# A change to a kernel

A Trainium2 kernel in Tile for eight cores. Each change is traced through the code before it is run; then its result is given, and at the end why.

## The inputs

From the reference program:

~~~python
kernel_name = 'mk_hybrid_d1_jaxref_r8_c53c1b'
~~~

The reference program's inputs, by name, type and shape, before any split over the cores:

~~~text
L0_attn_a_input_tensor: bfloat16 [8, 256, 128]
L0_attn_a_qkv_weight: bfloat16 [384, 128]
L0_attn_a_qkv_bias: bfloat16 [384]
L0_attn_a_out_weight: bfloat16 [128, 128]
L0_attn_a_out_bias: bfloat16 [128]
L0_attn_b_Wkqv: bfloat16 [16, 128, 264]
L0_attn_b_bkqv: bfloat16 [16, 264]
L0_attn_b_Wp: bfloat16 [128, 128]
L0_attn_b_bp: bfloat16 [128]
L0_ffn_router_w: bfloat16 [8, 128]
L0_ffn_router_b: bfloat16 [8]
L0_ffn_gate_w: bfloat16 [8, 512, 128]
L0_ffn_up_w: bfloat16 [8, 512, 128]
L0_ffn_down_w: bfloat16 [8, 128, 512]
~~~

## The kernel

This version passes the check below. Lines that stand in the diff are not repeated here, as marked.

~~~python
import math
from concourse import mybir
# ... lines 3 to 35 stand in the diff
                            pattern=[[1, 128]], channel_multiplier=-1)
def loads(nc, k, ins):
    sb = k.const
    xs = sb.tile([128, 2, 128], BF, name="xs")
    nc.sync.dma_start(out=xs[:], in_=ins["L0_attn_a_input_tensor"][0].rearrange("(t p) d -> p t d", t=2))
    k.xs = [xs[:, t] for t in range(2)]
    k.wqn = sb.tile([128, 3, 128], BF, name="wqn")
    nc.scalar.dma_start(out=k.wqn[:], in_=ins["L0_attn_a_qkv_weight"].rearrange("(a p) d -> p a d", p=128))
    k.row = sb.tile([1, 776], BF, name="row")
    nc.scalar.dma_start(out=k.row[0:1, 0:384], in_=ins["L0_attn_a_qkv_bias"][:].unsqueeze(0))
    nc.scalar.preload_act_table(AF.Exp)
    k.won = sb.tile([128, 128], BF, name="won")
    nc.sync.dma_start(out=k.won[:], in_=ins["L0_attn_a_out_weight"][:, :])
    k.rwn = sb.tile([8, 128], BF, name="rwn")
    nc.sync.dma_start(out=k.rwn[:], in_=ins["L0_ffn_router_w"][:, :])
    k.bqn = sb.tile([16, 128], BF, name="bqn")
    nc.sync.dma_start(out=k.bqn[:], in_=ins["L0_attn_b_bkqv"][:, 128:256])
    k.gT = sb.tile([128, 1, 4096], BF, name="gT")
    nc.sync.dma_start_transpose(out=k.gT[:], in_=ins["L0_ffn_gate_w"].rearrange("e f h -> (e f) h"))
    nc.sync.dma_start(out=k.row[0:1, 384:512], in_=ins["L0_attn_a_out_bias"][:].unsqueeze(0))
    nc.sync.dma_start(out=k.row[0:1, 640:648], in_=ins["L0_ffn_router_b"][:].unsqueeze(0))
    k.kqT = sb.tile([128, 2, 2048], BF, name="kqT")
    nc.sync.dma_start_transpose(out=k.kqT[:], in_=ins["L0_attn_b_Wkqv"].rearrange("h d e -> (h d) e")[:, 0:256])
    k.uT = sb.tile([128, 1, 4096], BF, name="uT")
    nc.sync.dma_start_transpose(out=k.uT[:], in_=ins["L0_ffn_up_w"].rearrange("e f h -> (e f) h"))
    k.dT = sb.tile([128, 4, 1024], BF, name="dT")
    nc.sync.dma_start_transpose(out=k.dT[:], in_=ins["L0_ffn_down_w"].rearrange("e h f -> (e h) f"))
    k.wvb = sb.tile([128, 16, 8], BF, name="wvb")
    nc.sync.dma_start(out=k.wvb[:], in_=ins["L0_attn_b_Wkqv"][:, :, 256:264].rearrange("h d e -> d h e"))
    k.wp = sb.tile([128, 128], BF, name="wp")
    nc.sync.dma_start(out=k.wp[:], in_=ins["L0_attn_b_Wp"][:, :])
# ... lines 67 to 364 stand in the diff
                for t in range(2):
                    cc.wait_inc(cc.sems[t], 16, acquire=[every[t][:]])
                    nc.sync.dma_start(out=out[:, t * 128:(t + 1) * 128, :].rearrange("r p d -> p r d"), in_=every[t][:])
~~~

## The check

Each version is built for the chip and then run in the instruction-level simulator with its race detector on. The run must end, and the outputs must be finite and agree with the reference within bounds. A version can fail by a data race, a semaphore race, a deadlock, NaN or inf, wrong values, a read of memory that it has not written, or a refusal by the build. The simulator fills memory that was never written with NaN and refuses most reads of bytes that still belong to an earlier tile. Tile gives a tile its slot at its first write; tiles of one tag take their slots in the order in which the code first writes them, while other ready work may be reordered; a deadlock over slots is found when the kernel is built.

## Change 1, to the kernel above

~~~diff
--- before.py
+++ after.py
@@ -3,33 +3,174 @@
 import concourse.bass as bass
 AF = mybir.ActivationFunctionType
 ALU = mybir.AluOpType
-AX = mybir.AxisListType
 BF = mybir.dt.bfloat16
 F32 = mybir.dt.float32
+U32 = mybir.dt.uint32
 C8 = ("core_a", "core_b", "hbm")
 EPS = 1e-5
-H = 16
 def input_shard_spec():
     return {"L0_attn_a_input_tensor": (C8, None, None)}
 class K:
     pass
+class Bank:
+    def __init__(self, cls):
+        self.cls, self.users, self.bank, self.t = cls, [], None, None
+    def f(self, n=512):
+        return self.t[:, 0:n]
+    def b(self, n=1024):
+        return self.t[:].bitcast(BF)[:, 0:n]
+class Op:
+    __slots__ = ("alts", "preds", "succ", "prio", "bias", "banks", "new", "start", "end", "eng", "idx", "fn", "up", "nm")
+LAT = {"PE": 196, "ACT": 165, "DVE": 165, "POOL": 165, "IN": 0}
+OWN = {"PE": 64, "ACT": 120, "DVE": 90, "POOL": 90, "IN": 0}
+GAP = {"PE": 0, "ACT": 10, "DVE": 55, "POOL": 60, "IN": 0}
+BANKS = {"sc": (0, 1, 2, 3), "misc": (4, 5), "acc": (6, 7)}
+class Sched:
+    def __init__(self):
+        self.ops, self.lastw, self.readers, self.bias = [], {}, {}, 0
+    def op(self, alts, R, W, after=(), nm=""):
+        o = Op()
+        o.alts, o.bias, o.banks, o.new, o.idx, o.nm = alts, self.bias, [], [], len(self.ops), nm
+        preds = set(after)
+        for k in R:
+            assert k in self.lastw, k
+            preds.add(self.lastw[k])
+            self.readers.setdefault(k, []).append(o)
+        for k in W:
+            if k in self.lastw:
+                preds.add(self.lastw[k])
+            preds.update(self.readers.get(k, ()))
+            self.lastw[k], self.readers[k] = o, []
+        preds.discard(o)
+        for k in list(R) + list(W):
+            v = k if isinstance(k, Bank) else k[0] if isinstance(k, tuple) and isinstance(k[0], Bank) else None
+            if v is not None and v not in o.banks:
+                o.banks.append(v)
+                if not v.users:
+                    o.new.append(v)
+                v.users.append(o)
+        o.preds = sorted(preds, key=lambda p: p.idx)
+        self.ops.append(o)
+        return o
+    def given(self, t, *W):
+        return self.op({"IN": (t, None)}, (), W)
+    def pe(self, cost, R, W, fn, **kw):
+        return self.op({"PE": (cost, fn)}, R, W, **kw)
+    def act(self, cost, R, W, fn, **kw):
+        return self.op({"ACT": (cost, fn)}, R, W, **kw)
+    def dve(self, cost, R, W, fn, **kw):
+        return self.op({"DVE": (cost, fn)}, R, W, **kw)
+    def pool(self, cost, R, W, fn, **kw):
+        return self.op({"POOL": (cost, fn)}, R, W, **kw)
+    def solve(self):
+        ops = self.ops
+        for o in ops:
+            o.succ = []
+        for o in ops:
+            for p in o.preds:
+                p.succ.append(o)
+        for o in reversed(ops):
+            c = min(a[0] for a in o.alts.values())
+            o.up = c + max([s.up + 200 for s in o.succ], default=0)
+            o.prio = o.up + o.bias
+        for o in ops:
+            o.start = None
+        free = dict.fromkeys(LAT, 0)
+        bank_free = [0] * 8
+        holder = [None] * 8
+        left = {o: len(o.preds) for o in ops}
+        ready = [o for o in ops if not o.preds]
+        order = []
+        def avail(v, eng):
+            best = None
+            for b in BANKS[v.cls]:
+                h = holder[b]
+                if h is None:
+                    t = 0
+                elif all(u.start is not None for u in h.users):
+                    t = max(u.end + (OWN if u.eng == eng else LAT)[u.eng] for u in h.users)
+                else:
+                    continue
+                if best is None or t < best[0]:
+                    best = (t, b)
+            return best
+        while ready:
+            cand = []
+            for o in ready:
+                for eng, (cost, _) in o.alts.items():
+                    if eng == "IN":
+                        cand.append((0, eng, o, cost, []))
+                        continue
+                    t = free[eng]
+                    for p in o.preds:
+                        t = max(t, p.end + (OWN if p.eng == eng else LAT)[p.eng])
+                    slots = []
+                    for v in o.new:
+                        a = avail(v, eng)
+                        if a is None:
+                            t = None
+                            break
+                        t = max(t, a[0])
+                        slots.append((v, a[1]))
+                    if t is not None:
+                        cand.append((t, eng, o, cost, slots))
+            assert cand, ("stuck", [o.nm for o in ready])
+            m = {}
+            for c in cand:
+                m[c[1]] = min(m.get(c[1], 1e18), c[0])
+            eng = min(m, key=lambda e: (m[e], e))
+            t, eng, o, cost, slots = max((c for c in cand if c[1] == eng and c[0] <= m[eng] + 80),
+                                         key=lambda c: (c[2].prio, -c[2].idx))
+            o.start, o.end, o.eng, o.fn = t, t + cost, eng, o.alts[eng][1]
+            if eng != "IN":
+                free[eng] = t + cost + GAP[eng]
+            for v, b in slots:
+                v.bank, holder[b] = b, v
+            order.append(o)
+            ready.remove(o)
+            for s in o.succ:
+                left[s] -= 1
+                if not left[s]:
+                    ready.append(s)
+        assert len(order) == len(ops)
+        self.order = sorted(order, key=lambda o: (o.start, o.idx))
+        return max(o.end for o in ops)
+    def emit(self, banks):
+        for o in self.order:
+            for v in o.new:
+                v.t = banks[v.bank]
+            if o.fn:
+                o.fn()
 def consts(nc, k):
     sb = k.const
     k.idb = sb.tile([128, 128], BF, name="idb")
     nc.gpsimd.memset(k.idb[:], 1.0)
     nc.gpsimd.affine_select(out=k.idb[:], in_=k.idb[:], compare_op=ALU.is_equal, fill=0.0, base=0,
                             pattern=[[-1, 128]], channel_multiplier=1)
+    k.wrm = sb.tile([128, 512], BF, name="wrm")
+    nc.vector.memset(k.wrm[:], 0.5)
     k.half = sb.tile([128, 2], F32, name="half")
     nc.gpsimd.memset(k.half[:], -0.5)
     k.wqk = sb.tile([128, 2, 16, 32], BF, name="wqk")
-    nc.vector.memset(k.wqk[:].rearrange("p a h j -> p (a h j)").bitcast(mybir.dt.uint32), 0)
+    nc.vector.memset(k.wqk[:].rearrange("p a h j -> p (a h j)").bitcast(U32), 0)
+    k.bqp = sb.tile([1, 16, 32], BF, name="bqp")
+    nc.vector.memset(k.bqp[:], 0.0)
+    k.ones = sb.tile([1, 128], BF, name="ones")
+    nc.vector.memset(k.ones[:], 1.0)
+    k.va = []
+    for n in range(4):
+        v = sb.tile([128, 16, 9], BF, name="va%d" % n)
+        nc.vector.memset(v[:, :, 8:9], 1.0)
+        k.va.append(v)
+def consts2(nc, k):
+    sb = k.const
     k.idf = sb.tile([128, 128], F32, name="idf")
     nc.gpsimd.tensor_copy(k.idf[:], k.idb[:])
-    k.ones = sb.tile([1, 128], BF, name="ones")
-    nc.gpsimd.memset(k.ones[:], 1.0)
-    k.iota8 = sb.tile([128, 8], F32, name="iota8")
+    k.idh = sb.tile([128, 128], BF, name="idh")
+    nc.gpsimd.tensor_scalar(k.idh[:], k.idb[:], 0.5, None, ALU.mult)
+    k.iota = sb.tile([128, 2, 8], U32, name="iota")
     for e in range(8):
-        nc.gpsimd.memset(k.iota8[:, e:e + 1], float(e))
+        nc.gpsimd.memset(k.iota[:, :, e:e + 1], e)
     k.cmask = sb.tile([128, 128], BF, name="cmask")
     nc.gpsimd.memset(k.cmask[:], 1.0)
     nc.gpsimd.affine_select(out=k.cmask[:], in_=k.cmask[:], compare_op=ALU.is_ge, fill=0.0, base=0,
@@ -67,298 +208,371 @@
     nc.sync.dma_start(out=k.row[0:1, 512:640], in_=ins["L0_attn_b_bp"][:].unsqueeze(0))
     nc.sync.dma_start(out=k.row[0:1, 648:776].rearrange("p (h e) -> p h e", h=16),
                       in_=ins["L0_attn_b_bkqv"][:, 256:264].unsqueeze(0))
-def prep(nc, k):
-    sb, ps = k.const, k.ps_misc
-    pt = ps.tile([128, 1024], BF, name="pt", tag="misc")
-    for a in range(3):
-        nc.tensor.transpose(pt[:, a * 128:(a + 1) * 128], k.wqn[:, a], k.idb[:])
-    nc.vector.tensor_copy(k.wqk[:, :, :, 0:8], pt[:, 0:256].rearrange("p (a h j) -> p a h j", a=2, j=8))
-    k.wv = sb.tile([128, 128], BF, name="wv")
-    nc.scalar.copy(k.wv[:], pt[:, 256:384])
-    k.bqp = sb.tile([1, 16, 32], BF, name="bqp")
-    nc.gpsimd.memset(k.bqp[:], 0.0)
-    nc.gpsimd.tensor_copy(k.bqp[:, :, 0:8], k.row[0:1, 0:128].rearrange("p (h j) -> p h j", j=8))
-    pb = ps.tile([128, 512], F32, name="pb", tag="misc")
-    for g in range(4):
-        nc.tensor.matmul(pb[:, g:g + 1], lhsT=k.bqp[0:1, 4 * g:4 * g + 4, :].rearrange("p a b -> p (a b)"),
-                         rhs=k.ones[0:1, 0:1], start=True, stop=True)
-    k.bq = sb.tile([128, 4], F32, name="bq")
-    nc.vector.tensor_copy(k.bq[:], pb[:, 0:4])
-def prep_late(nc, k):
-    sb, ps = k.const, k.ps_misc
-    pt = ps.tile([128, 1024], BF, name="pt2", tag="misc")
-    nc.tensor.transpose(pt[:, 0:128], k.won[:], k.idb[:])
-    nc.tensor.transpose(pt[:, 128:136], k.rwn[:], k.idb[0:8, 0:8])
-    nc.tensor.transpose(pt[:, 136:152], k.bqn[:], k.idb[0:16, 0:16])
-    k.late = sb.tile([128, 152], BF, name="late")
-    nc.vector.tensor_copy(k.late[:], pt[:, 0:152])
-    k.woT, k.rwT, k.bqbT = k.late[:, 0:128], k.late[:, 128:136], k.late[:, 136:152]
-def prep_b(nc, k):
-    sb = k.const
-    k.M = sb.tile([128, 16, 128], BF, name="M")
-    for r in range(4):
-        pm = k.ps_sc.tile([128, 512], F32, name="pm", tag="sc")
-        for j in range(4):
-            h = 4 * r + j
-            nc.tensor.matmul(pm[:, j * 128:(j + 1) * 128], lhsT=k.kqT[:, 1, h * 128:(h + 1) * 128],
-                             rhs=k.kqT[:, 0, h * 128:(h + 1) * 128], start=True, stop=True)
-        nc.scalar.copy(k.M[:, 4 * r:4 * r + 4].rearrange("p a b -> p (a b)"), pm[:])
-    pc = k.ps_sc.tile([128, 512], F32, name="pc", tag="sc")
-    for h in range(16):
-        nc.tensor.matmul(pc[:, h:h + 1], lhsT=k.kqT[:, 0, h * 128:(h + 1) * 128], rhs=k.bqbT[:, h:h + 1],
-                         start=True, stop=True)
-    k.cb = sb.tile([128, 16], BF, name="cb")
-    nc.scalar.copy(k.cb[:], pc[:, 0:16])
-def ln_T(nc, k, x, nm, lo=False):
-    wk = k.work
-    st = wk.tile([128, 6], F32, name="st" + nm)
-    mv = wk.tile([128, 2], F32, name="mv" + nm)
-    rs = wk.tile([128, 1], F32, name="rs" + nm)
-    dt = F32 if lo else BF
-    xn = wk.tile([128, 128], dt, name=("xnf" if lo else "xn") + nm)
-    nc.vector.bn_stats(st[:], x)
-    nc.vector.bn_aggr(mv[:], st[:])
-    nc.vector.tensor_scalar(rs[:], mv[:, 1:2], EPS, None, ALU.add)
-    nc.gpsimd.tensor_tensor(rs[:], rs[:], k.half[:, 0:1], ALU.pow)
-    nc.vector.tensor_scalar(xn[:], x, mv[:, 0:1], rs[:], ALU.subtract, ALU.mult)
-    pt = k.ps_misc.tile([128, 512 if lo else 1024], dt, name="ptx", tag="misc")
-    nc.tensor.transpose(pt[:, 0:128], xn[:], (k.idf if lo else k.idb)[:])
-    xT = wk.tile([128, 128], BF, name="xT" + nm)
-    nc.vector.tensor_copy(xT[:], pt[:, 0:128])
-    if not lo:
-        return xT
-    xl = wk.tile([128, 128], BF, name="xl" + nm)
-    nc.vector.tensor_tensor(xl[:], pt[:, 0:128], xT[:], ALU.subtract)
-    return xT, xl
-def attn_tail(nc, k, po, wT, brow, x, xout, nm):
-    wk = k.work
-    pp = k.ps_misc.tile([128, 512], F32, name="pp", tag="misc")
-    rc = wk.tile([128, 16, 1], F32, name="rc" + nm)
-    nc.vector.reciprocal(rc[:], po[:, :, 8:9])
-    on = wk.tile([128, 128], BF, name="on" + nm)
-    nc.vector.tensor_tensor(on[:].rearrange("p (h j) -> p h j", j=8), po[:, :, 0:8],
-                            rc[:].to_broadcast([128, 16, 8]), ALU.mult)
-    pt = k.ps_misc.tile([128, 1024], BF, name="pto", tag="misc")
-    nc.tensor.transpose(pt[:, 0:128], on[:], k.idb[:])
-    oT = wk.tile([128, 128], BF, name="oT" + nm)
-    nc.vector.tensor_copy(oT[:], pt[:, 0:128])
-    nc.tensor.matmul(pp[:, 0:128], lhsT=k.ones[0:1, 0:128], rhs=brow, start=True, stop=False)
-    nc.tensor.matmul(pp[:, 0:128], lhsT=oT[:], rhs=wT, start=False, stop=True)
-    nc.vector.tensor_tensor(xout, pp[:, 0:128], x, ALU.add)
-def values(nc, k, xT, wv, brow, nm):
-    va = k.work.tile([128, 16, 9], BF, name="va" + nm)
-    nc.gpsimd.memset(va[:, :, 8:9], 1.0)
-    pv = k.ps_misc.tile([128, 512], F32, name="pv", tag="misc")
-    nc.tensor.matmul(pv[:, 0:128], lhsT=k.ones[0:1, 0:128], rhs=brow, start=True, stop=False)
-    nc.tensor.matmul(pv[:, 0:128], lhsT=xT[:], rhs=wv, start=False, stop=True)
-    nc.vector.tensor_copy(va[:, :, 0:8], pv[:, 0:128].rearrange("p (h j) -> p h j", j=8))
-    return va
-class AttnA:
-    def __init__(self, nc, k, x, xout):
-        self.nc, self.k, self.x, self.xout = nc, k, x, xout
-        wk = k.work
-        xT = [ln_T(nc, k, x[t], "a%d" % t) for t in range(2)]
-        prep(nc, k)
-        self.q, self.k_ = [], []
-        for t in range(2):
-            for a, lst in ((0, self.q), (1, self.k_)):
-                pq = k.ps_sc.tile([128, 512], F32, name="pq", tag="sc")
-                for g in range(4):
-                    nc.tensor.matmul(pq[:, g * 128:(g + 1) * 128],
-                                     lhsT=k.wqk[:, a, 4 * g:4 * g + 4, :].rearrange("p a b -> p (a b)"),
-                                     rhs=xT[t][:], start=True, stop=True)
-                dst = wk.tile([128, 4, 128], BF, name="qk%d%d" % (a, t))
-                if a == 0:
-                    nc.vector.tensor_tensor(dst[:], pq[:].rearrange("p (g n) -> p g n", g=4),
-                                            k.bq[:].unsqueeze(2).to_broadcast([128, 4, 128]), ALU.add)
-                else:
-                    nc.scalar.copy(dst[:].rearrange("p g n -> p (g n)"), pq[:])
-                lst.append(dst)
-        self.va = [values(nc, k, xT[t], k.wv[:], k.row[0:1, 256:384], "a%d" % t) for t in range(2)]
-    def tile(self, qt):
-        nc, k = self.nc, self.k
-        po = k.ps_acc.tile([128, 16, 9], F32, name="po", tag="acc")
+def warm(nc, k, t, n):
+    for _ in range(n):
+        nc.tensor.matmul(t[:], lhsT=k.idb[:], rhs=k.wrm[:], start=True, stop=True)
+class Net:
+    def __init__(self, nc, k, s):
+        self.nc, self.k, self.s = nc, k, s
+    def tile(self, shape, dt, name):
+        return self.k.work.tile(shape, dt, name=name)
+    def prep(self):
+        nc, k, s = self.nc, self.k, self.s
+        k.wv = self.tile([128, 128], BF, "wv")
+        k.bq = self.tile([128, 4], F32, "bq")
+        k.late = self.tile([128, 152], BF, "late")
+        k.woT, k.rwT, k.bqbT = k.late[:, 0:128], k.late[:, 128:136], k.late[:, 136:152]
+        pt = Bank("misc")
+        def tr():
+            for a in range(3):
+                nc.tensor.transpose(pt.b()[:, a * 128:(a + 1) * 128], k.wqn[:, a], k.idb[:])
+        s.pe(200, ["wqn"], [pt], tr)
+        s.dve(330, [pt], ["wqk"], lambda: nc.vector.tensor_copy(
+            k.wqk[:, :, :, 0:8], pt.b()[:, 0:256].rearrange("p (a h j) -> p a h j", a=2, j=8)))
+        s.act(158, [pt], ["wv"], lambda: nc.scalar.copy(k.wv[:], pt.b()[:, 256:384]))
+        s.pool(200, ["row0"], ["bqp"], lambda: nc.gpsimd.tensor_copy(
+            k.bqp[:, :, 0:8], k.row[0:1, 0:128].rearrange("p (h j) -> p h j", j=8)))
+        pb = Bank("misc")
+        def bias():
+            for g in range(4):
+                nc.tensor.matmul(pb.f()[:, g:g + 1], lhsT=k.bqp[0:1, 4 * g:4 * g + 4, :].rearrange("p a b -> p (a b)"),
+                                 rhs=k.ones[0:1, 0:1], start=True, stop=True)
+        s.pe(110, ["bqp"], [pb], bias)
+        s.dve(70, [pb], ["bq"], lambda: nc.vector.tensor_copy(k.bq[:], pb.f(4)))
+    def prep_late(self):
+        nc, k, s = self.nc, self.k, self.s
+        pt = Bank("misc")
+        def tr():
+            nc.tensor.transpose(pt.b()[:, 0:128], k.won[:], k.idb[:])
+            nc.tensor.transpose(pt.b()[:, 128:136], k.rwn[:], k.idb[0:8, 0:8])
+            nc.tensor.transpose(pt.b()[:, 136:152], k.bqn[:], k.idb[0:16, 0:16])
+        s.pe(130, ["late0"], [pt], tr)
+        s.dve(150, [pt], ["late"], lambda: nc.vector.tensor_copy(k.late[:], pt.b()[:, 0:152]))
+    def prep_b(self):
+        nc, k, s = self.nc, self.k, self.s
+        k.M = self.tile([128, 16, 128], BF, "M")
+        k.cb = self.tile([128, 16], F32, "cb")
+        def unit(r):
+            pm = Bank("sc")
+            def mm():
+                for j in range(4):
+                    h = 4 * r + j
+                    nc.tensor.matmul(pm.f()[:, j * 128:(j + 1) * 128], lhsT=k.kqT[:, 1, h * 128:(h + 1) * 128],
+                                     rhs=k.kqT[:, 0, h * 128:(h + 1) * 128], start=True, stop=True)
+            s.pe(264, ["kqT"], [pm], mm)
+            dst = k.M[:, 4 * r:4 * r + 4].rearrange("p a b -> p (a b)")
+            s.op({"ACT": (478, lambda: nc.scalar.copy(dst, pm.f())),
+                  "DVE": (602, lambda: nc.vector.tensor_copy(dst, pm.f()))}, [pm], [("M", r)])
+        for r in range(4):
+            unit(r)
+        pc = Bank("sc")
+        def mm():
+            for h in range(16):
+                nc.tensor.matmul(pc.f()[:, h:h + 1], lhsT=k.kqT[:, 0, h * 128:(h + 1) * 128], rhs=k.bqbT[:, h:h + 1],
+                                 start=True, stop=True)
+        s.pe(420, ["kqT", "late"], [pc], mm)
+        s.dve(75, [pc], ["cb"], lambda: nc.vector.tensor_copy(k.cb[:], pc.f(16)))
+    def ln(self, x, xk, nm, lo=False):
+        nc, k, s = self.nc, self.k, self.s
+        dt = F32 if lo else BF
+        st, mv, rs = self.tile([128, 6], F32, "st" + nm), self.tile([128, 2], F32, "mv" + nm), self.tile([128, 2], F32, "rs" + nm)
+        xn = self.tile([128, 128], dt, "xn" + nm)
+        xT = self.tile([128, 128], BF, "xT" + nm)
+        s.dve(195, [xk], ["st" + nm], lambda: nc.vector.bn_stats(st[:], x))
+        s.dve(75, ["st" + nm], ["mv" + nm], lambda: nc.vector.bn_aggr(mv[:], st[:]))
+        s.dve(75, ["mv" + nm], ["ve" + nm], lambda: nc.vector.tensor_scalar(rs[:, 0:1], mv[:, 1:2], EPS, None, ALU.add))
+        s.pool(505, ["ve" + nm], ["rs" + nm], lambda: nc.gpsimd.tensor_tensor(rs[:, 1:2], rs[:, 0:1], k.half[:, 0:1], ALU.pow))
+        s.dve(200, [xk, "rs" + nm], ["xn" + nm], lambda: nc.vector.tensor_scalar(
+            xn[:], x, mv[:, 0:1], rs[:, 1:2], ALU.subtract, ALU.mult))
+        pt = Bank("misc")
+        v = (lambda: pt.f(128)) if lo else (lambda: pt.b(128))
+        s.pe(220 if lo else 66, ["xn" + nm], [pt], lambda: nc.tensor.transpose(v(), xn[:], (k.idf if lo else k.idb)[:]))
+        alts = {"DVE": (202 if lo else 131, lambda: nc.vector.tensor_copy(xT[:], v()))}
+        if not lo:
+            alts["ACT"] = (158, lambda: nc.scalar.copy(xT[:], v()))
+        s.op(alts, [pt], ["xT" + nm])
+        if not lo:
+            return xT
+        xl = self.tile([128, 128], BF, "xl" + nm)
+        s.dve(202, [pt, "xT" + nm], ["xl" + nm], lambda: nc.vector.tensor_tensor(xl[:], v(), xT[:], ALU.subtract))
+        return xT, xl
+    def tail(self, po, n, wT, wk, brow, x, xk, xout, ok, nm):
+        nc, k, s = self.nc, self.k, self.s
+        rc, on, oT = self.k.rc[nm], self.tile([128, 128], BF, "on" + nm), self.tile([128, 128], BF, "oT" + nm)
+        keys = [(po, i) for i in range(n)]
+        pv = lambda: po.f(144).rearrange("p (h j) -> p h j", j=9)
+        s.dve(75, keys, ["rc" + nm], lambda: nc.vector.reciprocal(rc, pv()[:, :, 8:9]))
+        s.dve(215, keys + ["rc" + nm], ["on" + nm], lambda: nc.vector.tensor_tensor(
+            on[:].rearrange("p (h j) -> p h j", j=8), pv()[:, :, 0:8], rc.to_broadcast([128, 16, 8]), ALU.mult))
+        pt, pp = Bank("misc"), Bank("misc")
+        s.pe(66, ["on" + nm], [pt], lambda: nc.tensor.transpose(pt.b(128), on[:], k.idb[:]))
+        s.op({"DVE": (131, lambda: nc.vector.tensor_copy(oT[:], pt.b(128))),
+              "ACT": (158, lambda: nc.scalar.copy(oT[:], pt.b(128)))}, [pt], ["oT" + nm])
+        def mm():
+            nc.tensor.matmul(pp.f(128), lhsT=k.ones[0:1, 0:128], rhs=brow, start=True, stop=False)
+            nc.tensor.matmul(pp.f(128), lhsT=oT[:], rhs=wT, start=False, stop=True)
+        s.pe(132, ["oT" + nm] + wk, [pp], mm)
+        s.dve(202, [pp, xk], [ok], lambda: nc.vector.tensor_tensor(xout, pp.f(128), x, ALU.add))
+    def values(self, xT, xk, wv, wk, brow, va, vk):
+        nc, k, s = self.nc, self.k, self.s
+        pv = Bank("misc")
+        def mm():
+            nc.tensor.matmul(pv.f(128), lhsT=k.ones[0:1, 0:128], rhs=brow, start=True, stop=False)
+            nc.tensor.matmul(pv.f(128), lhsT=xT[:], rhs=wv, start=False, stop=True)
+        s.pe(132, [xk] + wk, [pv], mm)
+        src = lambda: pv.f(128).rearrange("p (h j) -> p h j", j=8)
+        s.op({"DVE": (202, lambda: nc.vector.tensor_copy(va[:, :, 0:8], src())),
+              "ACT": (158, lambda: nc.scalar.copy(va[:, :, 0:8], src()))}, [pv], [vk])
+    def a_proj(self, a, t):
+        nc, k, s = self.nc, self.k, self.s
+        xT = self.axT[t]
+        pq = Bank("sc")
+        def mm():
+            for g in range(4):
+                nc.tensor.matmul(pq.f()[:, g * 128:(g + 1) * 128],
+                                 lhsT=k.wqk[:, a, 4 * g:4 * g + 4, :].rearrange("p a b -> p (a b)"),
+                                 rhs=xT[:], start=True, stop=True)
+        s.pe(264, ["wqk", "xTa%d" % t], [pq], mm)
+        dst = self.tile([128, 4, 128], BF, "qk%d%d" % (a, t))
+        self.qk[a][t] = dst
+        if a == 0:
+            s.dve(602, [pq, "bq"], ["qk0%d" % t], lambda: nc.vector.tensor_tensor(
+                dst[:], pq.f().rearrange("p (g n) -> p g n", g=4), k.bq[:].unsqueeze(2).to_broadcast([128, 4, 128]), ALU.add))
+        else:
+            s.act(478, [pq], ["qk1%d" % t], lambda: nc.scalar.copy(dst[:].rearrange("p g n -> p (g n)"), pq.f()))
+    def a_tile(self, qt):
+        nc, k, s = self.nc, self.k, self.s
+        po = Bank("acc")
+        self.apo[qt] = po
         sc = 1.0 / math.sqrt(8.0)
-        for gp in range(2):
-            for i in range(4):
-                r = slice(32 * i, 32 * i + 8)
-                S = k.ps_sc.tile([128, 2, 2, 128], F32, name="S", tag="sc")
+        q, kk = self.qk
+        def unit(gp, i2):
+            S = [Bank("sc") for _ in range(2)]
+            P = [self.tile([128, 2, 2, 128], BF, "P%d%d%d%d" % (qt, gp, i2, d)) for d in range(2)]
+            def mm():
                 for a in range(2):
                     for kt in range(2):
-                        nc.tensor.matmul(S[:, a, kt], lhsT=self.k_[kt][r, 2 * gp + a, :], rhs=self.q[qt][r, 2 * gp + a, :],
-                                         start=True, stop=True, tile_position=(32 * i, 0))
-                P = k.work.tile([128, 2, 2, 128], BF, name="P", tag="P", bufs=4)
-                nc.scalar.activation(P[:].rearrange("p a b c -> p (a b c)"), S[:].rearrange("p a b c -> p (a b c)"),
-                                     AF.Exp, scale=sc)
+                        for d in range(2):
+                            i = 2 * i2 + d
+                            r = slice(32 * i, 32 * i + 8)
+                            nc.tensor.matmul(S[d].f()[:, (2 * a + kt) * 128:(2 * a + kt + 1) * 128],
+                                             lhsT=kk[kt][r, 2 * gp + a, :], rhs=q[qt][r, 2 * gp + a, :],
+                                             start=True, stop=True, tile_position=(32 * i, 0))
+            s.pe(400, ["qk0%d" % qt, "qk10", "qk11"], S, mm)
+            for d in range(2):
+                self.a_exp.append(s.act(478, [S[d]], [("P", P[d].name)], lambda d=d: nc.scalar.activation(
+                    P[d][:].rearrange("p a b c -> p (a b c)"), S[d].f(), AF.Exp, scale=sc)))
+            def pv(d):
                 for a in range(2):
-                    h = 4 * (2 * gp + a) + i
+                    h = 4 * (2 * gp + a) + 2 * i2 + d
                     for kt in range(2):
-                        nc.tensor.matmul(po[:, h, :], lhsT=P[:, a, kt, :], rhs=self.va[kt][:, h, :],
+                        nc.tensor.matmul(po.f()[:, h * 9:h * 9 + 9], lhsT=P[d][:, a, kt, :], rhs=k.va[kt][:, h, :],
                                          start=kt == 0, stop=kt == 1)
-        self.po = po
-    def tail(self, qt):
-        k = self.k
-        attn_tail(self.nc, k, self.po, k.woT, k.row[0:1, 384:512], self.x[qt], self.xout[qt], "a%d" % qt)
-class AttnB:
-    def __init__(self, nc, k, x, xout):
-        self.nc, self.k, self.x, self.xout = nc, k, x, xout
-        self.xT, self.va, self.y, self.st = ([None, None] for _ in range(4))
-    def front(self, t):
-        nc, k = self.nc, self.k
-        xT = self.xT[t] = ln_T(nc, k, self.x[t], "b%d" % t)
-        y = self.y[t] = k.work.tile([128, 16, 128], BF, name="y%d" % t)
+            for d in range(2):
+                s.pe(110, [("P", P[d].name), "vaa0", "vaa1"], [(po, 4 * gp + 2 * i2 + d)], lambda d=d: pv(d))
+        for gp in range(2):
+            for i2 in range(2):
+                unit(gp, i2)
+    def b_front(self, t):
+        nc, k, s = self.nc, self.k, self.s
+        nm = "b%d" % t
+        xT = self.bxT[t] = self.ln(self.res[1][t], "r1%d" % t, nm)
+        y = self.y[t] = self.tile([128, 16, 128], BF, "y%d" % t)
+        def unit(r):
+            py = Bank("sc")
+            def mm():
+                for j in range(4):
+                    nc.tensor.matmul(py.f()[:, j * 128:(j + 1) * 128], lhsT=k.M[:, 4 * r + j], rhs=xT[:], start=True, stop=True)
+            s.pe(264, [("M", r), "xT" + nm], [py], mm)
+            def onact():
+                for j in range(4):
+                    nc.scalar.activation(y[:, 4 * r + j], py.f()[:, j * 128:(j + 1) * 128], AF.Identity,
+                                         bias=k.cb[:, 4 * r + j:4 * r + j + 1])
+            s.op({"DVE": (602, lambda: nc.vector.tensor_tensor(
+                y[:, 4 * r:4 * r + 4], py.f().rearrange("p (a b) -> p a b", a=4),
+                k.cb[:, 4 * r:4 * r + 4].unsqueeze(2).to_broadcast([128, 4, 128]), ALU.add)),
+                "ACT": (680, onact)}, [py, "cb"], [("y", t, r)])
         for r in range(4):
-            py = k.ps_sc.tile([128, 512], F32, name="py", tag="sc")
+            unit(r)
+        self.values(xT, "xT" + nm, k.wvb[:].rearrange("p h e -> p (h e)"), ["wvb"], k.row[0:1, 648:776], k.va[2 + t], "vab%d" % t)
+    def b_tile(self, qt):
+        nc, k, s = self.nc, self.k, self.s
+        po = Bank("acc")
+        self.bpo[qt] = po
+        sc = 1.0 / math.sqrt(128.0)
+        def unit(r):
+            P = [None, None]
+            def score(kt):
+                S = Bank("sc")
+                p = P[kt] = self.tile([128, 4, 128], BF, "Pb%d%d%d" % (qt, r, kt))
+                s.pe(264, ["xTb%d" % kt, ("y", qt, r)], [S], lambda: nc.tensor.matmul(
+                    S.f(), lhsT=self.bxT[kt][:], rhs=self.y[qt][:, 4 * r:4 * r + 4].rearrange("p a b -> p (a b)"),
+                    start=True, stop=True))
+                self.b_exp.append(s.act(478, [S], [("P", p.name)], lambda: nc.scalar.activation(
+                    p[:].rearrange("p a b -> p (a b)"), S.f(), AF.Exp, scale=sc), after=self.b_after))
+                if kt == qt:
+                    s.op({"DVE": (335, lambda: nc.vector.tensor_tensor(
+                        p[:], p[:], k.cmask[:].unsqueeze(1).to_broadcast([128, 4, 128]), ALU.mult)),
+                        "POOL": (579, lambda: nc.gpsimd.affine_select(
+                            out=p[:], in_=p[:], compare_op=ALU.is_ge, fill=0.0, base=0,
+                            pattern=[[0, 4], [1, 128]], channel_multiplier=-1))}, [("P", p.name)], [("P", p.name)])
+            for kt in reversed(range(qt + 1)):
+                score(kt)
+            def pv():
+                for j in range(4):
+                    h = 4 * r + j
+                    for kt in range(qt + 1):
+                        nc.tensor.matmul(po.f()[:, h * 9:h * 9 + 9], lhsT=P[kt][:, j], rhs=k.va[2 + kt][:, h, :],
+                                         start=kt == 0, stop=kt == qt)
+            s.pe(110 * (qt + 1), [("P", P[kt].name) for kt in range(qt + 1)] + ["vab%d" % kt for kt in range(qt + 1)],
+                 [(po, r)], pv)
+        for r in range(4):
+            unit(r)
+    def f_front(self, n, t, x, xk):
+        nc, k, s = self.nc, self.k, self.s
+        nm = "f%d%d" % (n, t)
+        xT, xl = self.ln(x, xk, nm, lo=True)
+        self.fxT[n][t] = xT
+        pl = Bank("misc")
+        def mm():
+            nc.tensor.matmul(pl.f(8), lhsT=k.ones[0:1, 0:128], rhs=k.row[0:1, 640:648], start=True, stop=False)
+            nc.tensor.matmul(pl.f(8), lhsT=xT[:], rhs=k.rwT, start=False, stop=False)
+            nc.tensor.matmul(pl.f(8), lhsT=xl[:], rhs=k.rwT, start=False, stop=True)
+        s.pe(90, ["xT" + nm, "xl" + nm, "late", "row1"], [pl], mm)
+        m8, ix = self.tile([128, 8], F32, "m8" + nm), self.tile([128, 8], U32, "ix" + nm)
+        lg, sh, th = self.tile([128, 8], F32, "lg" + nm), self.tile([128, 1], F32, "sh" + nm), self.tile([128, 8], F32, "th" + nm)
+        m, wc = self.tile([128, 3, 8], F32, "m" + nm), self.tile([128, 8], BF, "wc" + nm)
+        s.dve(75, [pl], ["lg" + nm], lambda: nc.vector.tensor_copy(lg[:], pl.f(8)))
+        s.dve(75, ["lg" + nm], ["m8" + nm], lambda: nc.vector.max(m8[:], lg[:]))
+        s.dve(140, ["m8" + nm], ["sh" + nm], lambda: nc.vector.tensor_scalar(
+            sh[:], m8[:, 0:1], m8[:, 1:2], -0.5, ALU.add, ALU.mult))
+        s.act(70, ["sh" + nm, "lg" + nm], ["th" + nm], lambda: nc.scalar.activation(th[:], lg[:], AF.Tanh, bias=sh[:]))
+        s.dve(75, ["m8" + nm, "lg" + nm], ["ix" + nm], lambda: nc.vector.max_index(ix[:], m8[:], lg[:]))
+        s.dve(80, ["ix" + nm], ["m" + nm], lambda: nc.vector.tensor_tensor(
+            m[:, 0:2], k.iota[:], ix[:, 0:2].unsqueeze(2).to_broadcast([128, 2, 8]), ALU.is_equal))
+        s.dve(75, ["m" + nm], ["n" + nm], lambda: nc.vector.tensor_tensor(m[:, 2], m[:, 0], m[:, 1], ALU.add))
+        s.dve(80, ["n" + nm, "th" + nm], ["wc" + nm], lambda: nc.vector.scalar_tensor_tensor(
+            wc[:], th[:], 1.0, m[:, 2], ALU.add, ALU.mult))
+        xw = self.xw[n][t] = self.tile([128, 8, 128], BF, "xw" + nm)
+        def half(hf):
+            pw = Bank("misc")
+            def mm():
+                for j in range(4):
+                    e = 4 * hf + j
+                    nc.tensor.matmul(pw.f()[:, j * 128:(j + 1) * 128], lhsT=wc[:, e:e + 1].to_broadcast([128, 128]),
+                                     rhs=k.idh[:], start=True, stop=True)
+            s.pe(264, ["wc" + nm], [pw], mm)
+            s.dve(602, [pw, "xT" + nm], [("xw" + nm, hf)], lambda: nc.vector.tensor_tensor(
+                xw[:, 4 * hf:4 * hf + 4], pw.f().rearrange("p (a b) -> p a b", a=4),
+                xT[:].unsqueeze(1).to_broadcast([128, 4, 128]), ALU.mult))
+        for hf in range(2):
+            half(hf)
+    def f_tile(self, n, t, x, xk, xout, ok, after, pool=()):
+        nc, k, s = self.nc, self.k, self.s
+        nm = "f%d%d" % (n, t)
+        acc = Bank("acc")
+        xT, xw = self.fxT[n][t], self.xw[n][t]
+        def unit(e):
+            G, U = Bank("sc"), Bank("sc")
+            sg = self.tile([128, 512], BF, "sg%s%d" % (nm, e))
+            hh = self.tile([128, 512], BF, "hh%s%d" % (nm, e))
+            def up(dst, w, r):
+                for j in range(4):
+                    c = e * 512 + j * 128
+                    nc.tensor.matmul(dst.f()[:, j * 128:(j + 1) * 128], lhsT=w[:, 0, c:c + 128], rhs=r, start=True, stop=True)
+            g = s.pe(264, ["gT", "xT" + nm], [G], lambda: up(G, k.gT, xT[:]))
+            self.silu.append(s.act(478, [G], [("sg", nm, e)], lambda: nc.scalar.activation(sg[:], G.f(), AF.Silu), after=after))
+            s.pe(264, ["uT", ("xw" + nm, e // 4)], [U], lambda: up(U, k.uT, xw[:, e]), after=[g])
+            if e in pool:
+                ub = self.tile([128, 512], BF, "ub%s%d" % (nm, e))
+                s.act(478, [U], [("ub", nm, e)], lambda: nc.scalar.copy(ub[:], U.f()))
+                s.pool(1107, [("sg", nm, e), ("ub", nm, e)], [("hh", nm, e)],
+                       lambda: nc.gpsimd.tensor_tensor(hh[:], sg[:], ub[:], ALU.mult))
+            else:
+                s.dve(602, [("sg", nm, e), U], [("hh", nm, e)], lambda: nc.vector.tensor_tensor(hh[:], sg[:], U.f(), ALU.mult))
+            return hh
+        hs = [unit(e) for e in range(8)]
+        order = [e for e in range(8) if e not in pool] + [e for e in range(8) if e in pool]
+        order = list(range(8))
+        def down(e):
             for j in range(4):
-                nc.tensor.matmul(py[:, j * 128:(j + 1) * 128], lhsT=k.M[:, 4 * r + j], rhs=xT[:], start=True, stop=True)
-            dst = y[:, 4 * r:4 * r + 4].rearrange("p a b -> p (a b)")
-            nc.vector.tensor_copy(dst, py[:])
-        va = values(nc, k, xT, k.wvb[:].rearrange("p h e -> p (h e)"), k.row[0:1, 648:776], "b%d" % t)
-        pe = k.ps_misc.tile([128, 512], F32, name="pe", tag="misc")
-        nc.tensor.matmul(pe[:, 0:16], lhsT=xT[:], rhs=k.cb[:], start=True, stop=True)
-        eb = k.work.tile([128, 16, 1], F32, name="eb%d" % t)
-        self.st[t] = pe, eb, va
-        self.va[t] = k.work.tile([128, 16, 9], BF, name="vb%d" % t)
-    def front2(self, t):
-        nc, k = self.nc, self.k
-        pe, eb, va = self.st[t]
-        nc.scalar.activation(eb[:].rearrange("p h o -> p (h o)"), pe[:, 0:16], AF.Exp, scale=1.0 / math.sqrt(128.0))
-        nc.vector.tensor_tensor(self.va[t][:], va[:], eb[:].to_broadcast([128, 16, 9]), ALU.mult)
-    def tile(self, qt):
-        nc, k = self.nc, self.k
-        po = k.ps_acc.tile([128, 16, 9], F32, name="po", tag="acc")
-        sc = 1.0 / math.sqrt(128.0)
-        for r in range(4):
-            P = []
-            for kt in range(qt + 1):
-                S = k.ps_sc.tile([128, 512], F32, name="Sb", tag="sc")
-                nc.tensor.matmul(S[:], lhsT=self.xT[kt][:], rhs=self.y[qt][:, 4 * r:4 * r + 4].rearrange("p a b -> p (a b)"),
-                                 start=True, stop=True)
-                p = k.work.tile([128, 4, 128], BF, name="Pb", tag="Pb", bufs=6)
-                nc.scalar.activation(p[:].rearrange("p a b -> p (a b)"), S[:], AF.Exp, scale=sc)
-                if kt == qt:
-                    if r % 2:
-                        nc.vector.tensor_tensor(p[:], p[:], k.cmask[:].unsqueeze(1).to_broadcast([128, 4, 128]), ALU.mult)
-                    else:
-                        nc.gpsimd.affine_select(out=p[:], in_=p[:], compare_op=ALU.is_ge, fill=0.0, base=0,
-                                                pattern=[[0, 4], [1, 128]], channel_multiplier=-1)
-                P.append(p)
-            for j in range(4):
-                h = 4 * r + j
-                for kt in range(qt + 1):
-                    nc.tensor.matmul(po[:, h, :], lhsT=P[kt][:, j], rhs=self.va[kt][:, h, :], start=kt == 0, stop=kt == qt)
-        self.po = po
-    def tail(self, qt):
-        k = self.k
-        attn_tail(self.nc, k, self.po, k.wp[:], k.row[0:1, 512:640], self.x[qt], self.xout[qt], "b%d" % qt)
-class Ffn:
-    def __init__(self, nc, k, x, xout, nm):
-        self.nc, self.k, self.x, self.xout, self.nm = nc, k, x, xout, nm
-        self.xT, self.xw = [None, None], [None, None]
-    def front(self, t):
-        nc, k, wk, nm = self.nc, self.k, self.k.work, "f%d" % t
-        xT, xl = ln_T(nc, k, self.x[t], nm, lo=True)
-        self.xT[t] = xT
-        pl = k.ps_misc.tile([128, 512], F32, name="pl", tag="misc")
-        nc.tensor.matmul(pl[:, 0:8], lhsT=k.ones[0:1, 0:128], rhs=k.row[0:1, 640:648], start=True, stop=False)
-        nc.tensor.matmul(pl[:, 0:8], lhsT=xT[:], rhs=k.rwT, start=False, stop=False)
-        nc.tensor.matmul(pl[:, 0:8], lhsT=xl[:], rhs=k.rwT, start=False, stop=True)
-        lg = wk.tile([128, 8], F32, name="lg" + nm)
-        m8 = wk.tile([128, 8], F32, name="m8" + nm)
-        ix = wk.tile([128, 8], mybir.dt.uint32, name="ix" + nm)
-        ixf = wk.tile([128, 2], F32, name="ixf" + nm)
-        d = wk.tile([128, 2], F32, name="d" + nm)
-        m = wk.tile([128, 4, 8], F32, name="m" + nm)
-        wc = wk.tile([128, 8], BF, name="wc" + nm)
-        nc.vector.tensor_copy(lg[:], pl[:, 0:8])
-        nc.vector.max(m8[:], lg[:])
-        nc.vector.tensor_tensor(d[:, 0:1], m8[:, 0:1], m8[:, 1:2], ALU.subtract)
-        nc.vector.max_index(ix[:], m8[:], lg[:])
-        nc.vector.tensor_copy(ixf[:], ix[:, 0:2])
-        for j in range(2):
-            nc.vector.tensor_scalar(m[:, j], k.iota8[:], ixf[:, j:j + 1], 0.5, ALU.is_equal, ALU.mult)
-        nc.vector.tensor_tensor(m[:, 2], m[:, 0], m[:, 1], ALU.add)
-        nc.vector.tensor_tensor(m[:, 3], m[:, 0], m[:, 1], ALU.subtract)
-        self.r = d, m, wc, xT, nm
-    def front2(self, t):
-        nc, k, wk = self.nc, self.k, self.k.work
-        d, m, wc, xT, nm = self.r
-        nc.scalar.activation(d[:, 1:2], d[:, 0:1], AF.Tanh, scale=0.5)
-        nc.vector.scalar_tensor_tensor(wc[:], m[:, 3], d[:, 1:2], m[:, 2], ALU.mult, ALU.add)
-        xw = self.xw[t] = wk.tile([128, 8, 128], BF, name="xw" + nm)
-        for hf in range(2):
-            pw = k.ps_sc.tile([128, 4, 128], F32, name="pw", tag="sc")
-            for j in range(4):
-                e = 4 * hf + j
-                nc.tensor.matmul(pw[:, j], lhsT=wc[:, e:e + 1].to_broadcast([128, 128]), rhs=k.idb[:], start=True, stop=True)
-            nc.vector.tensor_tensor(xw[:, 4 * hf:4 * hf + 4], pw[:], xT[:].unsqueeze(1).to_broadcast([128, 4, 128]), ALU.mult)
-    def tile(self, t):
-        nc, k, wk = self.nc, self.k, self.k.work
-        acc = k.ps_acc.tile([128, 128], F32, name="acc", tag="acc")
-        for e in range(8):
-            G = k.ps_sc.tile([128, 512], F32, name="G", tag="sc")
-            U = k.ps_sc.tile([128, 512], F32, name="U", tag="sc")
-            for j in range(4):
-                c = e * 512 + j * 128
-                nc.tensor.matmul(G[:, j * 128:(j + 1) * 128], lhsT=k.gT[:, 0, c:c + 128], rhs=self.xT[t][:], start=True, stop=True)
-            for j in range(4):
-                c = e * 512 + j * 128
-                nc.tensor.matmul(U[:, j * 128:(j + 1) * 128], lhsT=k.uT[:, 0, c:c + 128], rhs=self.xw[t][:, e], start=True, stop=True)
-            sg = wk.tile([128, 512], BF, name="sg", tag="sg", bufs=3)
-            nc.scalar.activation(sg[:], G[:], AF.Silu)
-            hh = wk.tile([128, 512], BF, name="hh", tag="hh", bufs=3)
-            nc.vector.tensor_tensor(hh[:], sg[:], U[:], ALU.mult)
-            for j in range(4):
-                nc.tensor.matmul(acc[:], lhsT=hh[:, j * 128:(j + 1) * 128], rhs=k.dT[:, j, e * 128:(e + 1) * 128],
-                                 start=e == 0 and j == 0, stop=e == 7 and j == 3)
-        nc.vector.tensor_tensor(self.xout[t], acc[:], self.x[t], ALU.add)
+                nc.tensor.matmul(acc.f(128), lhsT=hs[e][:, j * 128:(j + 1) * 128], rhs=k.dT[:, j, e * 128:(e + 1) * 128],
+                                 start=e == order[0] and j == 0, stop=e == order[-1] and j == 3)
+        for e in order:
+            s.pe(264, [("hh", nm, e), "dT"], [acc], lambda e=e: down(e))
+        s.dve(202, [acc, xk], [ok], lambda: nc.vector.tensor_tensor(xout, acc.f(128), x, ALU.add))
+    def build(self, res, xo):
+        nc, k, s = self.nc, self.k, self.s
+        self.res = res
+        self.axT, self.bxT, self.y, self.apo, self.bpo = ([None, None] for _ in range(5))
+        self.qk = [[None, None], [None, None]]
+        self.fxT, self.xw = ([[None, None], [None, None]] for _ in range(2))
+        self.a_exp, self.b_exp, self.silu = [], [], []
+        k.rcs = self.tile([128, 4, 16], F32, "rcs")
+        k.rc = {n: k.rcs[:, i].unsqueeze(2) for i, n in enumerate(("a0", "a1", "b0", "b1"))}
+        for t, ks in ((2500, ["xs0", "xs1"]), (3200, ["wqn", "row0"]), (3900, ["late0"]), (8100, ["gT", "row1"]),
+                      (12800, ["kqT"]), (16700, ["uT"]), (20600, ["dT"]), (22500, ["wvb", "wp"])):
+            s.given(t, *ks)
+        lead = 6000
+        s.bias = lead
+        for t in range(2):
+            self.axT[t] = self.ln(k.xs[t], "xs%d" % t, "a%d" % t)
+        self.prep()
+        for t in range(2):
+            self.a_proj(1, t)
+            self.a_proj(0, t)
+            self.values(self.axT[t], "xTa%d" % t, k.wv[:], ["wv"], k.row[0:1, 256:384], k.va[t], "vaa%d" % t)
+        self.prep_late()
+        for t in range(2):
+            s.bias = lead * (1 - t)
+            self.a_tile(t)
+            self.tail(self.apo[t], 8, k.woT, ["late", "row1"], k.row[0:1, 384:512], k.xs[t], "xs%d" % t, res[0][t], "r0%d" % t, "a%d" % t)
+        s.bias = 0
+        self.prep_b()
+        for n in range(2):
+            xi, ik = res[2 * n], "r%d" % (2 * n)
+            xd, dk = ((res[1], "r1"), (xo, "xo"))[n]
+            last = (self.a_exp, self.b_exp)[n]
+            s.bias = 0
+            sw = s.act(1283, [], ["silu%d" % n], lambda: nc.scalar.preload_act_table(AF.Silu), after=last)
+            for t in range(2):
+                s.bias = lead * (1 - t)
+                self.f_front(n, t, xi[t], ik + str(t))
+                self.f_tile(n, t, xi[t], ik + str(t), xd[t], dk + str(t), [sw], pool=(2, 5))
+            if n == 0:
+                s.bias = 0
+                sw = s.act(1283, [], ["exp"], lambda: nc.scalar.preload_act_table(AF.Exp), after=self.silu)
+                self.b_after = [sw]
+                for t in range(2):
+                    s.bias = lead * (1 - t)
+                    self.b_front(t)
+                for t in range(2):
+                    s.bias = lead * (1 - t)
+                    self.b_tile(t)
+                    self.tail(self.bpo[t], 4, k.wp[:], ["wp"], k.row[0:1, 512:640], res[1][t], "r1%d" % t,
+                              res[2][t], "r2%d" % t, "b%d" % t)
 def kernel(tc, ins, outs):
     nc = tc.nc
     out = outs[0]
     k = K()
-    ET = mybir.EngineType
     with tc.sbuf_pool(name="const", bufs=1) as k.const, tc.sbuf_pool(name="work", bufs=1) as k.work, \
-            tc.psum_pool(name="pss", bufs=4) as k.ps_sc, tc.psum_pool(name="psm", bufs=2) as k.ps_misc, \
-            tc.psum_pool(name="psa", bufs=2) as k.ps_acc:
+            tc.psum_pool(name="ps", bufs=1) as ps:
+        banks = [ps.tile([128, 512], F32, name="bank%d" % b) for b in range(8)]
         res = []
         for n in range(3):
             tl = [k.const.tile([128, 128], F32, name="x%d%d" % (n, t)) for t in range(2)]
             res.append([tl[0][:], tl[1][:]])
         xo = [k.const.tile([128, 128], BF, name="xo%d" % t) for t in range(2)]
-        with tc.manual_schedule(engines={ET.Activation, ET.Pool}):
+        every = [k.const.tile([128, 8, 128], BF, name="every%d" % t) for t in range(2)]
+        with tc.manual_schedule():
             loads(nc, k, ins)
             consts(nc, k)
-            A = AttnA(nc, k, k.xs, res[0])
-            F1 = Ffn(nc, k, res[0], res[1], "f")
-            B = AttnB(nc, k, res[1], res[2])
-            F2 = Ffn(nc, k, res[2], [xo[0][:], xo[1][:]], "g")
-            prep_late(nc, k)
-            A.tile(0)
-            A.tail(0)
-            F1.front(0)
-            A.tile(1)
-            prep_b(nc, k)
-            F1.front2(0)
-            A.tail(1)
-            F1.front(1)
-            F1.tile(0)
-            F1.front2(1)
-            B.front(0)
-            F1.tile(1)
-            B.front(1)
-            B.front2(0)
-            B.tile(0)
-            B.front2(1)
-            B.tail(0)
-            F2.front(0)
-            B.tile(1)
-            F2.front2(0)
-            B.tail(1)
-            F2.front(1)
-            F2.tile(0)
-            F2.front2(1)
-            F2.tile(1)
-            every = [k.const.tile([128, 8, 128], BF, name="every%d" % t) for t in range(2)]
+            warm(nc, k, banks[7], 7)
+            consts2(nc, k)
+            s = Sched()
+            Net(nc, k, s).build(res, [xo[0][:], xo[1][:]])
+            s.solve()
+            s.emit(banks)
             with tc.collective(replica_groups=[list(range(8))], shared_outs=[every[0][:], every[1][:]], sems=2) as cc:
                 for t in range(2):
                     cc.remote_dma_broadcast_einops(every[t][:], xo[t][:], remote_sem=cc.sems[t], repeat="R p f -> S p R f")
~~~

### Trace

1. The hunks, in the diff's order.
   - Header and scheduler: `AX` and `H` go, and `U32`, `Bank`, `Op` and `Sched` arrive. `BANKS` gives "sc" banks 0-3, "misc" banks 4-5 and "acc" banks 6-7.
   - Constants: `wrm`, `bqp`, `ones` and `va0..3` are set early, and `consts2` makes `idf`, `idh`, `iota` and `cmask`.
   - Network: `Net` replaces the old builders. Work tiles have unique names, and PSUM views come from `banks[b]`.
   - Attention A: two banks `S` per unit, with row tiles 2*i2 and 2*i2+1 interleaved.
   - Attention B: `cb` becomes F32 and is added to `y`; the `exp` factor on the values is gone.
   - FFN: router by `th`, `m`, `wc`; experts 2 and 5 multiply on Pool.
   - `kernel`: eight [128, 512] F32 PSUM tiles, `manual_schedule()` over all engines, and `warm` on bank 7. The collective keeps its form, and `every` moves up.

2. PSUM space. Each bank tile is 512*4 = 2048 bytes, so eight fill 16 KiB exactly, which is PSUM's size per partition. The pools `pss`, `psm` and `psa` are removed. `b()` views a bank as 1024 BF elements, and transposes write even runs from even starts: 128, 8 and 16 wide. That fits the word-pair rule in the Trainium skill's PSUM page.

3. Can an operation be emitted before a predecessor? `t = max(t, p.end + ...)` makes every start later than each predecessor's end. An "IN" operation has start 0 and `fn` None. Sorting by `(o.start, o.idx)` therefore keeps dependencies.

4. Can `v.t` be None at a use? The keys `(po, i)` give the `pv` operations no mutual edge, and only the first has `po` in `o.new`. In `a_tile(0)` the units tie in priority and the lower idx wins, so exp d=0 precedes exp d=1 and `pv(0)` becomes ready first. Banks 6 and 7 start with no holder. A later `po` or `acc` depends by data on the tail that freed a bank. No reversal appears.

5. Can G banks starve the scores? `Silu` waits on the preload, which waits on all exps of both tiles, while G of tile 0 has bias 6000. Four early Gs could hold banks 0-3. For n=0, tile 1's scores can run while tail 0 and its LayerNorm, several microseconds of summed costs, are under way. For n=1, the last B1 score falls after about four exps. The f10 `xT` needs B0's masks, values, tail (about 2.7 us) and LN (about 2.5 us) after the B0 exps. A rough sum puts the last score about 2 us ahead. This is not proved, but the "stuck" assertion looks unlikely.

6. Bank assignment when one operation opens two banks. The score operation is `s.pe(400, [...], S, mm)` with `S = [Bank("sc") for _ in range(2)]`. In `op`, both have empty `users`, so `o.new = [S0, S1]`. In `solve` the loop is `for v in o.new: a = avail(v, eng)`, followed by `slots.append((v, a[1]))`. Does the second call exclude the bank found by the first? `avail` reads only `holder` and `users`. `holder` changes only after selection, in `for v, b in slots: v.bank, holder[b] = b, v`. Both calls see the same state and the same class, so both return the same (t, b).

7. By hand, unit (0,0) of tile 0. If `avail(S0)` returns bank b, `avail(S1)` returns bank b. `slots` is `[(S0,b),(S1,b)]`, both `.bank` fields become b, and `holder[b]` ends as S1. `emit` sets both `v.t` to `banks[b]`. The middle unit (1,0) and the last unit (1,1) take the same path. All eight score operations of attention A share one bank between their two halves.

8. What `mm` then writes. With a=0, kt=0, d=0 it writes columns 0:128 with `tile_position=(0, 0)`. With d=1 it writes the same columns 0:128 with `tile_position=(32, 0)`. The next pair does this at 128:256, and the last pair at 384:512. For i2=1 the row tiles are 64 and 96. Both matmuls have `start=True`, so in queue order the second overwrites the first.

9. Is anything ordering the pair? Both are TensorE instructions on one queue, adjacent, with no wait between them. The Trainium skill's PSUM page says that two TensorE writes from different row tiles of one tiling mode into one bank and quadrant collide: the error is raised at four or more fp32 columns, and software has to keep them apart. Here there are 128 columns over all four quadrants. The removed code gave each i its own `S` tile and ran its four matmuls in one row tile, so adjacent row tiles had different banks. The new code breaks that separation.

10. The value consequence if the pair runs in order. `P[0]` and `P[1]` are both `Exp` of `S[1]`'s scores. Head 4*(2gp+a)+2*i2 then uses the probabilities of the head above it. The values stay finite. Whether the output leaves the bounds depends on score sizes, and the input scale is left out.

11. Remaining places.
    - Other multi-bank cases: `pt, pp` in `tail` and `G, U` in `f_tile` are opened by separate operations, so each `o.new` holds one bank.
    - Router: the top expert gets 1+tanh((m1-m2)/2) and the second gets 1-tanh of the same. `idh` holds 0.5, so the weights are the two-way softmax. `iota` and `ix` are small integers, exact in fp32.
    - B bias: score = x_k·(Mx_q + cb), which equals the former multiplicative exp factor. `cb` is a [128, 1] F32 pointer per head.
    - Pool operands: `hh`, `sg` and `ub` are SBUF, and `ub` comes from `scalar.copy(U)`, so Pool never reads PSUM.
    - `va[:, :, 8:9]` is set to 1.0 for all four tiles, and later writes touch only 0:8. `bqp` is zeroed before its copy. `warm` reads `idb` and `wrm`, both written before it.
    - Collective: `wait_inc(cc.sems[t], 16, acquire=...)` keeps its per-t form.

12. Weighing. The certain fault is the duplicated bank in attention A: on every schedule `S0` and `S1` alias, and two row tiles write one bank back to back with nothing between. It is met first, at the first score operation, as a PSUM bank conflict. If the simulator orders matmuls strictly, the same fault shows later as wrong attention for half the heads, or stays inside the bounds if scores are small. The bank starvation of step 5 ranks well below. The forecast is a bank conflict between row tiles.

Verdict before the run: it fails with a data race (chance of passing: 32 in 100).

### Result

The version failed with a data race.

~~~text
concourse.bass_interp.WorkerRaceCondition: Worker process crashed during simulation: 1 (exit code 1), 2 (exit code 1), 3 (exit code 1), 4 (exit code 1), 5 (exit code 1), 6 (exit code 1), 7 (exit code 1), 8 (exit code 1)
Worker 1 raised bass_rust.PsumBankConflict: PSUM bank conflict (core 0): PE WRITE(bank0_103) and the earlier PE WRITE(bank0_103) both use PSUM bank 0, partitions 0-31, and nothing orders them: the earlier instruction is PE instruction #80 and engine PE is only synchronized with PE instructions through #70. PSUM collision: two Tensor Engine matmuls from different row tiles (stationary operands at SBUF partitions 0 and 32, tiling mode 32x128) write the same PSUM bank quadrant (partitions 0-127 and 0-127) without ordering. The PE array runs different row tiles of one tiling mode concurrently; on  [cut]
Prior Instruction I-447 :  PE Matmult wait:S[DVE_88]>=21 out=[dt.float32@bank0_103_set:[[512, 128], [1, 128]]] in=[dt.bfloat16@qk00_211_set:[[512, 8], [1, 128]], dt.bfloat16@qk10_210_set:[[512, 8], [1, 128]]] start_tensor_calc=True stop_tensor_calc=True tile_size=(32, 128) tile_position=(0, 0) ldweights=False  layer=timed_kernel
Current Instruction I-448 :  PE Matmult out=[dt.float32@bank0_103_set:[[512, 128], [1, 128]]] in=[dt.bfloat16@qk00_211_set+16384:[[512, 8], [1, 128]], dt.bfloat16@qk10_210_set+16384:[[512, 8], [1, 128]]] start_tensor_calc=True stop_tensor_calc=True tile_size=(32, 128) tile_position=(32, 0) ldweights=False  layer=timed_kernel
Prior Instruction Traceback:
File "kernel.py", line 575, in kernel
s.emit(banks)
File "kernel.py", line 143, in emit
o.fn()
File "kernel.py", line 358, in mm
nc.tensor.matmul(S[d].f()[:, (2 * a + kt) * 128:(2 * a + kt + 1) * 128],
Current Instruction Traceback:
File 
~~~

## Trying a fix

Steps 6 to 9 found this: `S0` and `S1` get one bank. In the message, I-447 with `tile_position=(0, 0)` and I-448 with `(32, 0)` both write `bank0_103`, unordered. The message is cut after this. `avail` must skip banks already in `slots`, which covers every multi-bank operation.

~~~diff
--- before.py
+++ after.py
@@ -82,7 +82,9 @@
         ready = [o for o in ops if not o.preds]
         order = []
-        def avail(v, eng):
+        def avail(v, eng, taken):
             best = None
             for b in BANKS[v.cls]:
+                if b in taken:
+                    continue
                 h = holder[b]
                 if h is None:
@@ -107,5 +109,5 @@
                     slots = []
                     for v in o.new:
-                        a = avail(v, eng)
+                        a = avail(v, eng, [b for _, b in slots])
                         if a is None:
                             t = None
~~~

The two halves of a score operation now get distinct "sc" banks, and each bank sees one row tile until its `Exp` has read it. A score operation then needs two of four banks at once, so early G banks could trip the "stuck" assertion. The tail and LayerNorm before the first G cost longer than the remaining A1 scores should need. Later network code has not run and may hide another fault. Chance of passing: 80 in 100.

The patched version passed the check.

The run confirms that separate banks remove the conflict and that the later code passes too, though the patched version was not run on a chip. The patch cures the fault: each half keeps its own scores. It gives up no part of the change; a score operation now waits until two "sc" banks can be had. The "stuck" assertion did not fire. No other printed operation opens two banks, so no other place needs mending.

## Why change 1 failed

The deciding rule, from the Trainium skill's PSUM page, is that different row tiles of one tiling mode may not write one bank and quadrant unordered. That page measured error 1004 at such widths, so the same fault is to be expected on a chip. Before the change, each row tile had its own `S` from a pool with `bufs=4`, and a bank was written again only after its `Exp` had read it.

The trace in hindsight. Steps 6 to 9 decided it, and they hold.

The count in step 7, "All eight score operations of attention A", is right: `a_tile` has 2 by 2 units per tile, over two tiles. Step 3 is slightly too strong in saying that every start is later than each predecessor's end: `LAT["IN"]` is 0, so an operation can start exactly when an "IN" predecessor ends. Its conclusion stands, since every predecessor still starts earlier than its successor.

Step 5's bank starvation rested on rough sums. The first run's traceback stands in `s.emit(banks)`, after `s.solve()`, so the "stuck" assertion had not fired there. The patched version passes with the same `BANKS` and biases, though with separate banks, so the doubt is settled for both. The value effect in step 10 was not run, and whether it leaves the bounds rested on the left-out input scale.

To carry over. When a change adds a hand-written bank allocator, check an operation that opens two buffers of one class: each pick must exclude the picks already made for that operation. Then check which row tiles write the resulting banks.
